# A change to a kernel

A Trainium2 kernel in raw Bass. Each change is traced through the code before it is run; then its result is given, and at the end why.

## The inputs

From the reference program:

~~~python
kernel_name = 'mk_xattn_ffn_d1_seqx_r4_6466b8'
~~~

The reference program's inputs, by name, type and shape:

~~~text
x: float32 [16, 128, 512]
ctx_2048: float32 [16, 128, 512]
L0_xattn_Wq: float32 [512, 512]
L0_xattn_Wk: float32 [128, 512]
L0_xattn_Wv: float32 [128, 512]
L0_xattn_Wfc: float32 [512, 512]
L0_xattn_bfc: float32 [512]
L0_ffn_w_gating: float32 [2, 512, 2048]
L0_ffn_w_linear: float32 [2048, 512]
~~~

## The kernel

This version passes the check below. Parts that the changes do not touch are left out, as marked.

~~~python
from contextlib import ExitStack
import concourse.bass as bass
from concourse import mybir
F32 = mybir.dt.float32
F32R = mybir.dt.float32r
F16 = mybir.dt.float16
BF16 = mybir.dt.bfloat16
FP8 = mybir.dt.float8e4
ALU = mybir.AluOpType
ACT = mybir.ActivationFunctionType
AX_X = mybir.AxisListType.X
AX_XY = mybir.AxisListType.XY
P = 128
D = 512
KT = D // P
BATCHES = 16
SEQ = 128
NB = 2
TOK = NB * SEQ
NP = BATCHES // NB
RING = 4 * NB
HEADS, GROUPS, HD = 32, 8, 16
HPG = HEADS // GROUPS
PAIRS = GROUPS // 2
HIDDEN = 2048
HT = HIDDEN // P
EPS = 1e-5
FP8_MAX = 240.0
QUARTER = HD ** -0.5
TILES = NB * GROUPS
LAG = 3
PBUF = LAG + 1
P32BUF = 3
# ... lines 34 to 39 stand in the diff
MAX_ROWS = 2
SROWS = 96
SGROUPS = HPG
NSG = NB * SGROUPS
UH = 4
UPB = HT // UH
W_KV, W_Q, W_FC, W_GATE, W_LIN = 0, 1, 3, 5, 5 + HT
CHUNKS = W_LIN + HT // 2
STAGES = 3
W_PLACE = ["q0", "q1", "q2", "st0", "st1", "p0", "p1", "st2", "x4", "x6", "g0", "g1"]
W_AHEAD, W_FREE = 2, len(W_PLACE)
W_PLACE += ["st0", "st1", "st2", "x4", "x6", "g0", "g1", "st0", "st1"]
W_PLACE += [("st2", "x6", "st0", "st1")[n % 4] for n in range(CHUNKS - W_LIN)]
W_DVE = [8, 10, 12, 14, 16, 18, 20] + list(range(W_LIN, CHUNKS, 2))
W_CLAMPED = [c for c in range(W_GATE, CHUNKS) if c not in W_DVE]
CLAMP_SLOTS = ((2, 5, 8, 10, 12, 14, 16), (3, 5, 8, 11))
DVE_SLOTS = ((3, 5, 7, 9, 11, 13, 15), (3, 5, 8, 11))
W_PARTS = (1, 1, 1, 1, 1)
WARM = 28
SLOTS = TILES + LAG + 1
# ... lines 60 to 70 stand in the diff
           False: dict(turn=0, project=(4, 5, 6, 7), residual=8, rstd=8, norm=9, turn2=13)}
def up_batches(p):
    if p < 0:
        return []
    got = [b for b in (NB * p - 1, NB * p) if b >= 0]
    return got + [NB * p + 1] if p == NP - 1 else got
def down_slots(p):
    got = up_batches(p - 1)
    return list(zip((0, GROUPS + 1) if len(got) > 1 else (GROUPS + 1,), got))
def units_through(p):
    return UPB * sum(len(up_batches(r)) for r in range(p + 1))
# ... lines 82 to 88 stand in the diff
    seq = [(("X", 0, 0), "G0"), (("X", 0, 1), "G1"), (("K", 0), "A0"), (("V", 0), "A1"),
           (("Q", 0, 0), "T0"), (("Q", 0, 1), "T1")]
    for g, name in enumerate("OAGO"):
        seq += pair(("S", 0, 0, g), name)
    seq += [(("M", 0, 0), "T0")]
    for g, name in enumerate("AGAG"):
        seq += pair(("S", 0, 1, g), name)
    for p in range(NP):
        q = p + 1
        if q < NP:
            seq += [(("K", q), "A0"), (("V", q), "A1")]
        seq += [(("M", p, 1), "A0")]
        if q < NP:
            seq += [(("X", q, 0), "A1"), (("X", q, 1), "A0"), (("Q", q, 0), "A1"), (("Q", q, 1), "A0")]
            for i in range(NB):
                for g in range(SGROUPS):
                    seq += pair(("S", q, i, g), "T" if early_group(q, i, g) else "A")
# ... lines 106 to 112 left out
def xattn_ffn_kernel(nc, x_d, ctx_d, w_d, bfc_d, out_d):
    ctx = ExitStack()
    with ctx:
        def sb(name, shape, dt):
            return ctx.enter_context(nc.sbuf_tensor(name, shape, dt))
        def sem(name):
            return ctx.enter_context(nc.semaphore(name))
        wk = sb("wk", [P, 2, KT, P], F32R)
        wv = sb("wv", [P, KT, 2, P], F32R)
        wq = sb("wq", [P, 2, KT, D], F32R)
        wfc = sb("wfc", [P, 2, KT, D], F32R)
        wgate8 = sb("wgate8", [P, HT, KT, 2, P], FP8)
        wlin8 = sb("wlin8", [P, HT, D], FP8)
        bias = sb("bias", [P, D], F32)
# ... lines 127 to 133 left out
        xr = sb("xr", [P, RING, D], F32)
# ... lines 135 to 137 left out
        xn = sb("xn", [P, NB, D], F32)
# ... lines 139 to 144 left out
        vt = sb("vt", [P, 2, NB, GROUPS, VW], BF16)
# ... lines 146 to 156 left out
        ao = sb("ao", [P, NB, D], F32)
        aoT = sb("aoT", [P, 2, KT, P], F32R)
        xn2 = sb("xn2", [P, NB, D], FP8)
# ... lines 160 to 162 left out
        gate = sb("gate", [P, 2, UH * SEQ], BF16)
        ff = sb("ff", [P, 2, UH * SEQ], BF16)
        prod = sb("prod", [P, 2, UH * SEQ], BF16)
        act8 = sb("act8", [P, NB, HT, SEQ], FP8)
        bn1 = sb("bn1", [P, NB, 6], F32)
        mv1 = sb("mv1", [P, NB, 2], F32)
        var1 = sb("var1", [P, NB], F32)
        rstd1 = sb("rstd1", [P, NB], F32)
        bn2 = sb("bn2", [P, NB, 6], F32)
        mv2 = sb("mv2", [P, NB, 2], F32)
        var2 = sb("var2", [P, NB], F32)
        rstd2 = sb("rstd2", [P, NB], F32)
        pairs = {name: ctx.enter_context(nc.psum_tensor(f"banks_{name}", [P, 2, D], F32)) for name in "ATOG"}
        A, T, O, G = ([pairs[name][:, n, :] for n in range(2)] for name in "ATOG")
        bank_named = {f"{name}{n}": pair[n] for name, pair in (("A", A), ("T", T), ("O", O), ("G", G)) for n in range(2)}
        up_bank = [(G[0], G[1]), (O[0], O[1])]
        x_in = [sem(f"x_in{r}") for r in range(RING)]
        c_in = sem("c_in")
        w_in = {name: sem(f"w_in_{name}") for name in dict.fromkeys(W_PLACE)}
        b_in = sem("b_in")
        k_masked, k_stacked, k_masked_first = sem("k_masked"), sem("k_stacked"), sem("k_masked_first")
        q_stacked = [sem(f"q_stacked{h}") for h in range(PAIRS)]
        m_stacked = [sem(f"m_stacked{i}") for i in range(NB)]
        stored = [sem(f"stored{r}") for r in range(RING)]
        parity_ok, filled, consts, sel_in, zeroed, ident8_ok = (
            sem("parity_ok"), sem("filled"), sem("consts"), sem("sel_in"), sem("zeroed"), sem("ident8_ok"))
        w_hi, w_clamp, w_cast, w_conv = sem("w_hi"), sem("w_clamp"), sem("w_cast"), sem("w_conv")
        w_lo = [sem(f"w_lo{c}") for c in range(W_GATE)]
        wk_lo = sem("wk_lo")
        c_hi, c_lo = sem("c_hi"), sem("c_lo")
        stat1, mv1_ok, var1_ok, rstd1_ok, xn_ok = (
            sem("stat1"), sem("mv1_ok"), sem("var1_ok"), sem("rstd1_ok"), sem("xn_ok"))
        xT_done, xT_hi, xT_lo = sem("xT_done"), sem("xT_hi"), sem("xT_lo")
        k_done, k_hi, k_lo = sem("k_done"), sem("k_hi"), sem("k_lo")
        v_done, v_half, v_sum, v_hi, v_rest, v_mid, v_ok = (
# ... lines 198 to 203 stand in the diff
        aoT_done, aoT_hi, aoT_lo, fc_done = sem("aoT_done"), sem("aoT_hi"), sem("aoT_lo"), sem("fc_done")
        x1_ok, stat2, mv2_ok, var2_ok, rstd2_ok, xn2_ok, x2T_done, x2T_ok = (
            sem("x1_ok"), sem("stat2"), sem("mv2_ok"), sem("var2_ok"), sem("rstd2_ok"), sem("xn2_ok"),
            sem("x2T_done"), sem("x2T_ok"))
        gate_done, ff_done, ff_ok, gelu_ok, prod_ok, act_ok = (
            sem("gate_done"), sem("ff_done"), sem("ff_ok"), sem("gelu_ok"), sem("prod_ok"), sem("act_ok"))
        lin_done, out_ok = sem("lin_done"), sem("out_ok")
        def tok(i):
            return slice(i * SEQ, (i + 1) * SEQ)
        def chunk_place(c):
            name = W_PLACE[c]
            if name[0] == "s":
# ... lines 216 to 219 left out
            return xr[:, r:r + 2, :].rearrange("p b n -> p (b n)")
# ... lines 221 to 233 left out
        def bank_free(key):
# ... lines 235 to 238 left out
                return v_sum, q + 1
            if kind == "X":
                return xT_lo, NB * q + key[2] + 1
            if kind == "Q":
                return q_lo, 2 * q + key[2] + 1
            if kind == "S":
                return max_ok, NSG * q + SGROUPS * key[2] + key[3] + 1
            return mrow_ok, NB * q + key[2] + 1
        def bank_of(*key):
            return bank_named[BANK_AT[key]]
        def group_banks(q, i, g):
            return pairs[BANK_AT["S", q, i, g, 0][0]]
# ... lines 251 to 263 stand in the diff
            return G[0]
        block = ctx.enter_context(nc.Block())
        @block.sync
        def _(sp):
            def load_chunk(c):
                before = [e for e in range(c) if W_PLACE[e] == W_PLACE[c]]
                if before:
                    sp.wait_ge(*chunk_free(before[-1]))
                sp.dma_start(chunk_place(c), w_d[c]).then_inc(chunk_in(c)[0], 16)
            def load_x(q):
                for b in (NB * q, NB * q + 1):
                    r = b % RING
                    if b >= RING:
                        sp.wait_ge(stored[r], 16 * (b // RING))
                    elif f"x{r - r % 2}" in W_PLACE:
                        sp.wait_ge(*chunk_free(last_of(f"x{r - r % 2}")))
                    sp.dma_start(xr[:, r, :], x_d[b]).then_inc(x_in[r], 16)
# ... lines 281 to 284 left out
            def mask_k(q):
                sp.wait_ge(k_hi, 2 * (q + 1))
                sp.wait_ge(s_done, NSG * q)
# ... lines 288 to 290 left out
            def stack_k(q, hp):
                if hp == 0:
                    sp.wait_ge(k_lo, 2 * (q + 1))
                    if q >= 2:
                        sp.wait_ge(st_done, TILES * (q - 1))
                for slot, part in enumerate((0, 0, 1)):
                    sp.dma_start(ks[32 * slot:32 * slot + 32, q % 2, hp, :, :].bitcast(F32),
                                 khl[32 * hp:32 * hp + 32, part, :, :].bitcast(F32)).then_inc(k_stacked, 16)
            def stack_q(q, hp):
                if hp == (0 if q else PAIRS // 2):
                    sp.wait_ge(q_lo, 2 * (q + 1))
                    if q:
                        sp.wait_ge(st_done, TILES * q)
# ... lines 304 to 308 left out
                for slot, part in enumerate((0, 1, 0)):
                    sp.dma_start(qs[32 * slot:32 * slot + 32, hp, :, :].bitcast(F32),
                                 cq[32 * hp:32 * hp + 32, part, :, :].bitcast(F32)).then_inc(q_stacked[hp], 16)
# ... lines 312 to 316 left out
            def store(b):
                sp.wait_ge(out_ok, b + 1)
                sp.dma_start(out_d[b], xr[:, b % RING, :]).then_inc(stored[b % RING], 16)
# ... lines 320 to 337 left out
            for p in range(NP):
                q = p + 1
                downs = up_batches(p - 1)
# ... lines 341 to 374 left out
            for b in up_batches(NP - 1):
                store(b)
            for r in range(RING):
                sp.wait_ge(stored[r], 16 * (BATCHES // RING))
        @block.tensor
        def _(pe):
# ... lines 381 to 387 left out
            def warm_up():
                pe.wait_ge(consts, 1)
                for _ in range(WARM):
                    pe.transpose(O[1][:, 0:P], ident[:, :], ident[:, :])
# ... lines 392 to 402 left out
            def project_v(q, b):
# ... lines 404 to 408 left out
                for k in range(KT):
                    for part in (1, 0):
                        mm = pe.matmul(out, cx[:, part, k, tok(b)], wv[:, k, :, :].rearrange("p a n -> p (a n)"),
                                       start=k == 0 and part == 1, stop=k == KT - 1 and part == 0)
                if b == NB - 1:
                    mm.then_inc(v_done, 1)
            def turn_x(q, i):
                if q == 0 and i == 0:
                    pe.wait_ge(consts, 1)
                pe.wait_ge(xn_ok, NB * q + i + 1)
                take_bank("X", q, i)
                for k in range(KT):
                    mm = pe.transpose(bank_of("X", q, i)[:, k * P:(k + 1) * P], xn[:, i, k * P:(k + 1) * P], ident[:, :])
                mm.then_inc(xT_done, 1)
# ... lines 423 to 436 left out
            def scores(q, i, j):
# ... lines 438 to 441 left out
                if early_group(q, i, j):
                    pe.wait_ge(phi_ok, TILES * q)
# ... lines 444 to 451 left out
            def turn_max(q, i):
                pe.wait_ge(max_ok, NSG * q + SGROUPS * (i + 1))
# ... lines 454 to 457 left out
                elif q:
                    pe.wait_ge(phi_ok, TILES * q)
                pe.transpose(m_bank(q, i)[:, 0:P], mneg[:, i, :].bitcast(F32), ident[:, :]).then_inc(mT_done, 1)
            def scores_t(p, n):
# ... lines 462 to 470 left out
                if n >= 2:
                    pe.wait_ge(phi_ok, TILES * p + n - 1)
                elif p >= 2:
                    if n == 0:
                        pe.wait_ge(x2T_ok, NB * (p - 1) + 1)
                    else:
                        pe.wait_ge(x1_ok, NB * (p - 1) + 1)
                elif p == 1:
                    pe.wait_ge(phi_ok, TILES * p - 1 + n)
                rows = slice(0, SROWS + MAX_ROWS)
                pe.matmul(T[n % 2][:, :], ks[rows, p % 2, g // 2, g % 2, tok(i)], qs[rows, g // 2, :, tok(i)],
                          start=True, stop=True).then_inc(st_done, 1)
            def weigh_values(p, n):
# ... lines 484 to 487 left out
                if n % 2 == 0:
                    if m >= 2:
                        pe.wait_ge(ao_ok, SUMS * p + m - 1)
                    elif p:
                        pe.wait_ge(gelu_ok, units_through(p - 1))
                        pe.wait_ge(ff_ok, units_through(p - 1))
                pe.wait_ge(plo_ok, TILES * p + n + 1)
                for j in range(HPG):
                    c = (HPG * (n % 2) + j) * VW
                    out = O[m % 2][:, c:c + VW]
                    pe.matmul(out, plo[:, (TILES * p + n) % PBUF, j * SEQ:(j + 1) * SEQ], vt[:, p % 2, i, g, :],
                              start=True, stop=False)
                    mm = pe.matmul(out, phi[:, (TILES * p + n) % PBUF, j * SEQ:(j + 1) * SEQ], vt[:, p % 2, i, g, :],
                                   start=False, stop=True)
                mm.then_inc(pv_done, 1)
            def turn_out(b):
                p = b // NB
# ... lines 505 to 513 stand in the diff
                for k in range(KT):
                    mm = pe.transpose(chain_banks(b)[0][:, k * P:(k + 1) * P], ao[:, b % NB, k * P:(k + 1) * P], ident[:, :])
                mm.then_inc(aoT_done, 1)
            def project_out(b, lo, hi):
                if lo == 0:
                    if b == 0:
                        pe.wait_ge(*chunk_free(W_FC))
                        pe.wait_ge(*chunk_free(W_FC + 1))
                    if b == BATCHES - 1:
                        pe.wait_ge(x1_ok, b)
                    elif not chain_in_e(b):
                        pe.wait_ge(phi_ok, TILES * (b // NB + 1))
                        if b // NB + 1 < NP:
                            pe.wait_ge(max_ok, early_done(b // NB + 1))
                    pe.wait_ge(aoT_lo, b + 1)
                for k in range(lo, hi):
                    mm = three(chain_banks(b)[1][:, :], [aoT[:, h, k, :] for h in range(2)],
                               [wfc[:, h, k, :] for h in range(2)], k == 0, k == KT - 1)
                if hi == KT:
                    mm.then_inc(fc_done, 1)
            def turn_x2(b):
                if b == 0:
# ... lines 536 to 541 stand in the diff
                                   start=True, stop=True)
                mm.then_inc(x2T_done, 1)
            def up(p, k, part):
                b, v = up_batches(p)[k // UPB], k % UPB
                u = UPB * b + v
                out = up_bank[u % 2][part]
                if part == 0:
                    if b == 0:
                        for c in range(W_GATE + UH * v, W_GATE + UH * (v + 1)):
                            pe.wait_ge(*chunk_free(c))
                    if v == 0:
                        pe.wait_ge(x2T_ok, b + 1)
                if k >= 2:
                    pe.wait_ge(ff_ok if part else gelu_ok, u - 1)
                elif k == 1:
# ... lines 557 to 562 stand in the diff
                                       start=kk == 0, stop=kk == KT - 1)
                mm.then_inc(ff_done if part else gate_done, 1)
            def down(b, lo, hi):
                if lo == 0:
                    pe.wait_ge(act_ok, UPB * (b + 1))
                    if b == BATCHES - 1:
                        pe.wait_ge(out_ok, b - 1)
                    elif b >= BATCHES - 3:
                        pe.wait_ge(mrow_ok, BATCHES)
                    else:
                        if b % NB or b == 0:
                            pe.wait_ge(gelu_ok, units_through((b + 1) // NB) - 1)
# ... lines 575 to 608 left out
            for g in range(2, SGROUPS):
                scores(0, 0, g)
            turn_max(0, 0)
            for g in range(SGROUPS):
                scores(0, 1, g)
            for p in range(NP):
                first, q = p == 0, p + 1
                downs = down_slots(p)
                chain, c_b = CHAIN_E[first], max(0, NB * p - 1)
                early = 0
                for n in range(SLOTS):
                    if n < TILES:
# ... lines 621 to 626 stand in the diff
                        if at <= n < at + GROUPS:
                            down(b, 2 * (n - at), 2 * (n - at) + 2)
                    if q < NP:
                        prepare(q, n)
                    if n == S_MAX:
                        turn_max(p, 1)
                    for k in range(KT):
                        if n == chain["project"][k]:
                            project_out(c_b, k, k + 1)
                    if n == (chain["turn2"] if q < NP else LAST_TURN2):
                        turn_x2(c_b)
                    if q < NP:
                        for g in range(early, early + S_EARLY.get(n, 0)):
                            scores(q, 0, g)
                        early += S_EARLY.get(n, 0)
# ... lines 642 to 649 stand in the diff
                        turn_max(q, 0)
                    up(p, k, 0)
                    if p and k == 1:
                        project_out(c_b, 0, KT)
                    if p and k == 3:
                        turn_x2(c_b)
                    for g in range(early, early + S_UNITS[ups][k]):
                        scores(q, *divmod(g, SGROUPS))
                    early += S_UNITS[ups][k]
                    up(p, k, 1)
                    if first and k == M_UNIT_0:
                        turn_max(q, 0)
                    if p == NP - 1:
                        if k == 4:
                            project_out(c_b + 1, 0, KT)
                        if k == 7:
                            turn_x2(c_b + 1)
                            down(c_b - 1, 0, HT)
            down(BATCHES - 2, 0, HT)
            down(BATCHES - 1, 0, HT)
        @block.scalar
        def _(act):
# ... lines 672 to 678 left out
            def chunk_cast(c):
                act.wait_ge(w_clamp, W_CLAMPED.index(c) + 1)
                act.activation(chunk_fp8(c), chunk_place(c), ACT.Copy, saturate=False).then_inc(w_cast, 1)
# ... lines 682 to 710 left out
            def xT_high(q, i):
                act.wait_ge(xT_done, NB * q + i + 1)
# ... lines 713 to 725 left out
            def weights(p, n):
                e = TILES * p + n
# ... lines 728 to 734 left out
                act.activation(p32[:, e % P32BUF, :], T[n % 2][:, :], ACT.Exp, scale=QUARTER).then_inc(p32_ok, 1)
                if e >= PBUF:
                    act.wait_ge(pv_done, e - PBUF + 1)
                act.activation(phi[:, e % PBUF, :], T[n % 2][:, :], ACT.Exp, scale=QUARTER).then_inc(phi_ok, 1)
            def out_hi(b):
                act.wait_ge(aoT_done, b + 1)
                if b:
                    act.wait_ge(fc_done, b)
                act.copy(aoT[:, 0, :, :], chain_banks(b)[0][:, :].rearrange("p (k n) -> p k n", k=KT)).then_inc(aoT_hi, 1)
            def x2_out(b):
                act.wait_ge(x2T_done, b + 1)
                if b >= NB:
                    act.wait_ge(ff_done, UPB * (b - 1))
                act.activation(x2T[:, b % NB, :, :], chain_banks(b)[2][:, :].rearrange("p (k n) -> p k n", k=KT), ACT.Copy,
                               saturate=False).then_inc(x2T_ok, 1)
            def gate_out(u):
                act.wait_ge(gate_done, u + 1)
                if u >= 2:
                    act.wait_ge(prod_ok, u - 1)
                act.activation(gate[:, u % 2, :], up_bank[u % 2][0][:, :], ACT.Gelu_apprx_tanh).then_inc(gelu_ok, 1)
            def ff_out(u):
                act.wait_ge(ff_done, u + 1)
                act.copy(ff[:, u % 2, :], up_bank[u % 2][1][:, :]).then_inc(ff_ok, 1)
# ... lines 758 to 761 left out
            def select_rows(b):
# ... lines 763 to 765 left out
                act.copy(ks[SROWS:P, b, :, :, :], sel.broadcast_to([P - SROWS, PAIRS, 2, TOK])).then_inc(sel_in, 1)
            def identity_fp8():
                act.activation(ident8[:, :], ident[:, :], ACT.Copy, saturate=False).then_inc(ident8_ok, 1)
# ... lines 769 to 780 left out
            def stack_first(hp):
# ... lines 782 to 786 left out
                for slot, part in enumerate((0, 1, 0)):
                    act.dma_start(qs[32 * slot:32 * slot + 32, hp, :, :].bitcast(F32),
                                  cq[32 * hp:32 * hp + 32, part, :, :].bitcast(F32)).then_inc(q_stacked[hp], 16)
# ... lines 790 to 819 left out
            clamped = list(W_CLAMPED[W_AHEAD:])
            for p in range(NP):
                first, q = p == 0, p + 1
                chain, c_b = CHAIN_E[first], max(0, NB * p - 1)
                for n in range(SLOTS):
                    if n < TILES:
                        weights(p, n)
                    if n == S_MAX:
                        max_rows(p, 1)
                    if first and n == SLOTS - 2:
                        select_rows(1)
                    if p < 2 and n - 2 in CLAMP_SLOTS[p]:
# ... lines 832 to 837 stand in the diff
                        if n == S_K[1]:
                            keys_hi(q)
                        if n == S_V[1]:
                            values_half(q)
                        if n == S_V[1] + 1:
                            values_hi(q)
                        for i in range(NB):
                            if n == S_X[i]:
                                xT_high(q, i)
                        if n == S_V[1] + 3:
                            values_mid(q)
                        for h in range(2):
                            if n == S_Q[first][4 * h + 3]:
                                queries_hi(q, h)
                    if n == TILES - 1:
                        gelu_table()
                ups = len(up_batches(p)) * UPB
# ... lines 855 to 862 stand in the diff
                        max_rows(q, 0)
                    gate_out(u)
                    if p and k == 3:
                        x2_out(c_b)
                    ff_out(u)
                    if first and k == M_UNIT_0:
                        max_rows(q, 0)
                    if p == NP - 1 and k == 7:
                        x2_out(c_b + 1)
                    if q + 1 < NP and k in (ups - 3, ups - 2):
                        context_hi(q + 1, k - ups + 3)
                if q < NP:
                    exp_table()
        @block.vector
        def _(dve):
            def low(dst, src, high):
                return dve.tensor_tensor(dst, src, high.bitcast(F32), ALU.subtract)
# ... lines 880 to 886 left out
                weight_lo(c, [(w[:, 1, rows, :], chunk_place(c).rearrange("p (k n) -> p k n", k=2), w[:, 0, rows, :])])
            def chunk(c):
                dve.wait_ge(*chunk_in(c))
                dve.tensor_scalar(chunk_fp8(c), chunk_place(c), FP8_MAX, -FP8_MAX, ALU.min, ALU.max,
                                  saturate=False).then_inc(w_conv, 1)
            def norm_stats(q):
                for i in range(NB):
                    b = NB * q + i
                    dve.wait_ge(x_in[b % RING], 16 * (b // RING + 1))
                    dve.bn_stats(bn1[:, i, :], xr[:, b % RING, :]).then_inc(stat1, 1)
                for i in range(NB):
                    dve.wait_ge(stat1, NB * q + i + 1)
# ... lines 899 to 908 stand in the diff
                rows = slice(2 * h, 2 * h + 2)
                dve.wait_ge(c_hi, 2 * q + h + 1)
                low(cx[:, 1, rows, :], cin[:, rows, :], cx[:, 0, rows, :]).then_inc(c_lo, 1)
            def keys_lo(q):
                dve.wait_ge(k_hi, 2 * (q + 1))
                for a in range(2):
                    dve.scalar_tensor_tensor(khl[:, 1, a, :], bank_of("K", q)[:, 0:TOK], parity[:, a:a + 1],
                                             khl[:, 0, a, :].bitcast(F32), ALU.mult, ALU.subtract).then_inc(k_lo, 1)
            def values_sum(q):
                dve.wait_ge(v_half, q + 1)
                dve.tensor_tensor(vsum[:, :, :], bank_of("V", q)[:, :].rearrange("p (b a n) -> p b a n", b=NB, a=2)[:, :, 0, :],
# ... lines 920 to 929 left out
            def maxima(q, i, j):
                dve.wait_ge(s_done, NSG * q + SGROUPS * i + j + 1)
# ... lines 932 to 934 left out
                dve.tensor_reduce(dst[:, :, :, j].rearrange("p a r -> p r a"),
                                  group_banks(q, i, j)[:, :, :].rearrange("p h (r a k) -> p (h r) a k", r=2, a=2),
                                  AX_X, ALU.max, negate=True).then_inc(max_ok, 1)
            def orec(b):
                return O[b][:, UHEADS * VW:UHEADS * VW + UHEADS].rearrange("p (h o) -> p h o", o=1)
            def sums(p, m):
                b = m % 2
                o = O[b][:, 0:UHEADS * VW].rearrange("p (h c) -> p h c", h=UHEADS)
                dve.wait_ge(pv_done, TILES * p + 2 * m + 2)
                dve.reciprocal(orec(b), o[:, :, VW - 1:VW]).then_inc(orec_ok, 1)
                dve.wait_ge(orec_ok, SUMS * p + m + 1)
                dve.tensor_reduce(osum[:, b, :].rearrange("p (h d) -> p h d", h=UHEADS),
                                  o[:, :, 0:VPARTS * HD].rearrange("p h (a d) -> p h d a", a=VPARTS),
                                  AX_X, ALU.add).then_inc(osum_ok, 1)
            def divide(p, m):
# ... lines 950 to 954 left out
                dve.tensor_tensor(ao[:, i, u * P:(u + 1) * P].rearrange("p (h d) -> p h d", h=UHEADS),
                                  osum[:, b, :].rearrange("p (h d) -> p h d", h=UHEADS),
                                  orec(b).broadcast_to([P, UHEADS, HD]),
                                  ALU.mult).then_inc(ao_ok, 1)
            def out_lo(b):
                dve.wait_ge(aoT_hi, b + 1)
                low(aoT[:, 1, :, :], chain_banks(b)[0][:, :].rearrange("p (k n) -> p k n", k=KT), aoT[:, 0, :, :]).then_inc(aoT_lo, 1)
            def residual(b):
                i = b % NB
                x1 = xr[:, b % RING, :]
                dve.wait_ge(xb_ok, b + 1)
                dve.wait_ge(fc_done, b + 1)
                dve.tensor_tensor(x1, x1, chain_banks(b)[1][:, :], ALU.add).then_inc(x1_ok, 1)
                dve.wait_ge(x1_ok, b + 1)
                dve.bn_stats(bn2[:, i, :], x1).then_inc(stat2, 1)
                dve.wait_ge(stat2, b + 1)
                dve.bn_aggr(mv2[:, i, :], bn2[:, i, :]).then_inc(mv2_ok, 1)
                dve.wait_ge(mv2_ok, b + 1)
                dve.tensor_scalar(var2[:, i:i + 1], mv2[:, i, 1:2], EPS, None, ALU.add).then_inc(var2_ok, 1)
            def norm2_apply(b):
                i = b % NB
                dve.wait_ge(rstd2_ok, b + 1)
                if b >= NB:
# ... lines 978 to 983 stand in the diff
                dve.tensor_tensor(prod[:, u % 2, :], gate[:, u % 2, :], ff[:, u % 2, :], ALU.mult).then_inc(prod_ok, 1)
            def act_fp8(u):
                b, v = divmod(u, UPB)
                if b >= NB and v == 0:
                    dve.wait_ge(lin_done, b - 1)
                dve.wait_ge(prod_ok, u + 1)
                dve.tensor_scalar(act8[:, b % NB, UH * v:UH * (v + 1), :].rearrange("p h n -> p (h n)"), prod[:, u % 2, :],
                                  FP8_MAX, -FP8_MAX, ALU.min, ALU.max, saturate=False).then_inc(act_ok, 1)
            def finish(b):
                x1 = xr[:, b % RING, :]
                dve.wait_ge(lin_done, b + 1)
# ... lines 995 to 1005 left out
            for i in range(NB):
                norm_apply(0, i)
# ... lines 1008 to 1022 left out
            for p in range(NP):
                first, q = p == 0, p + 1
                chain, c_b = CHAIN_E[first], max(0, NB * p - 1)
                downs = down_slots(p)
                early = 0
                for n in range(SLOTS + 1):
                    m, odd = divmod(n - LAG - 1, 2)
                    if q < NP and n < SLOTS:
                        for g in range(early, early + M_EARLY.get(n, 0)):
                            maxima(q, 0, g)
                        early += M_EARLY.get(n, 0)
                    for at, b in downs:
                        if n == at + GROUPS:
                            finish(b)
                    if odd and 0 <= m < SUMS:
# ... lines 1038 to 1047 stand in the diff
                        if n == S_K[1] + 1:
# ... lines 1049 to 1057 stand in the diff
                            if n == S_Q[first][4 * h + 3] + 1:
                                queries_lo(q, h)
                    if odd and 0 <= m < SUMS:
                        divide(p, m)
                    if p < 2 and n in DVE_SLOTS[p]:
# ... lines 1063 to 1072 stand in the diff
                        early = sum(S_EARLY.values())
                    if p and k == 2:
                        norm2_apply(c_b)
                    if p == NP - 1 and k == 5:
                        out_lo(c_b + 1)
                    for g in range(early, early + S_UNITS[ups][k]):
# ... lines 1079 to 1086 stand in the diff
                    if p == NP - 1 and k == 6:
                        residual(c_b + 1)
# ... lines 1089 to 1096 stand in the diff
        @block.gpsimd
        def _(pool):
            def norm_rstd(q):
                pool.wait_ge(var1_ok, q + 1)
                pool.tensor_tensor(rstd1[:, :], var1[:, :], half_neg[:, :], ALU.pow).then_inc(rstd1_ok, 1)
            def norm2_rstd(b):
                i = b % NB
                pool.wait_ge(var2_ok, b + 1)
                pool.tensor_tensor(rstd2[:, i:i + 1], var2[:, i:i + 1], half_neg[:, 0:1], ALU.pow).then_inc(rstd2_ok, 1)
            def context_lo(q, h):
                rows = slice(2 * h, 2 * h + 2)
                pool.wait_ge(c_hi, 2 * q + h + 1)
                pool.tensor_tensor(cx[:, 1, rows, :], cin[:, rows, :], cx[:, 0, rows, :].bitcast(F32), ALU.subtract).then_inc(c_lo, 1)
            def values_rest(q):
                pool.wait_ge(v_hi, q + 1)
                pool.tensor_tensor(vrest[:, :, :].rearrange("p b (g d) -> p b g d", g=GROUPS),
                                   vsum[:, :, :].rearrange("p b (g d) -> p b g d", g=GROUPS),
                                   vt[:, q % 2, :, :, 0:HD], ALU.subtract).then_inc(v_rest, 1)
            def values_low(q):
                pool.wait_ge(v_mid, q + 1)
                pool.tensor_tensor(vt[:, q % 2, :, :, 2 * HD:3 * HD], vrest[:, :, :].rearrange("p b (g d) -> p b g d", g=GROUPS),
                                   vt[:, q % 2, :, :, HD:2 * HD], ALU.subtract).then_inc(v_ok, 1)
            def weights_lo(p, n):
                e = TILES * p + n
                pool.wait_ge(phi_ok, e + 1)
                pool.tensor_tensor(plo[:, e % PBUF, :], p32[:, e % P32BUF, :], phi[:, e % PBUF, :],
                                   ALU.subtract).then_inc(plo_ok, 1)
            def add_bias(q, i):
                x1 = xr[:, (NB * q + i) % RING, :]
                if q == 0 and i == 0:
                    pool.wait_ge(b_in, 16)
                pool.wait_ge(xn_ok, NB * q + i + 1)
                pool.tensor_tensor(x1, x1, bias[:, :], ALU.add).then_inc(xb_ok, 1)
            def weight_low(c, dst, src, high):
                pool.wait_ge(w_hi, c + 1)
                pool.tensor_tensor(dst, src, high.bitcast(F32), ALU.subtract).then_inc(w_lo[c], 1)
# ... lines 1133 to 1144 stand in the diff
            pool.memset(ident[:, :], 0.0).then_inc(filled, 1)
            pool.memset(max_sel[:, :, :], 0.0).then_inc(filled, 1)
            pool.memset(half_neg[:, :], -0.5)
            pool.wait_ge(filled, 2)
            pool.affine_select(out=ident[:, :], in_=ident[:, :], compare_op=ALU.not_equal, fill=1.0, base=0,
                               pattern=[[-1, P]], channel_multiplier=1).then_inc(filled, 1)
            pool.wait_ge(filled, 3)
            rows = max_sel[SROWS:P, :, :]
            pool.affine_select(out=rows, in_=rows, compare_op=ALU.not_equal, fill=1.0, base=0,
                               pattern=[[-1, 2], [0, P]], channel_multiplier=1).then_inc(filled, 1)
            pool.wait_ge(filled, 4)
            pool.memset(mneg[:, :, :].bitcast(F32), 0.0).then_inc(consts, 1)
            pool.memset(vt[:, :, :, :, VW - 1:VW], 1.0)
# ... lines 1158 to 1162 left out
            for i in range(NB):
                add_bias(0, i)
# ... lines 1165 to 1170 left out
            for h in range(2):
                context_lo(1, h)
            clamped = list(W_CLAMPED[W_AHEAD:])
            for p in range(NP):
                first, q = p == 0, p + 1
                chain, c_b = CHAIN_E[first], max(0, NB * p - 1)
                for n in range(SLOTS):
                    if n < TILES:
                        weights_lo(p, n)
                    if q < NP:
                        if n == S_NORM:
                            norm_rstd(q)
                        if n == S_V[1] + 2:
                            values_rest(q)
                        if n == S_V[1] + 4:
# ... lines 1186 to 1209 stand in the diff
    import concourse.bacc as bacc
    from concourse.bass_utils import run_bass_kernel_spmd
    def host(name):
        return np.asarray(inputs[name])
    x = host("x")
    ctx = host("ctx_2048").reshape(NP, TOK, KT, P).transpose(0, 3, 2, 1)
    wk = host("L0_xattn_Wk").T.reshape(KT, P, P).transpose(1, 0, 2)
    wv = host("L0_xattn_Wv").T.reshape(KT, P, P).transpose(1, 0, 2)
    wq = host("L0_xattn_Wq").reshape(GROUPS, HPG, HD, KT, P).transpose(4, 3, 1, 0, 2)
    wfc = host("L0_xattn_Wfc").T.reshape(KT, P, D).transpose(1, 0, 2)
    gate = host("L0_ffn_w_gating").reshape(2, KT, P, HT, P).transpose(3, 2, 1, 0, 4)
    lin = host("L0_ffn_w_linear").reshape(HT // 2, 2, P, D).transpose(0, 2, 1, 3)
    w = np.concatenate([
# ... lines 1223 to 1225 left out
        gate.reshape(HT, P, CHUNK),
# ... lines 1227 to 1232 left out
    out = nc.dram_tensor("out", (BATCHES, SEQ, D), F32, kind="ExternalOutput").ap()
# ... lines 1234 to 1236 left out
~~~

## The check

Each version is built for the chip and then run in the instruction-level simulator with its race detector on. The run must end, and the outputs must be finite and agree with the reference within bounds. A version can fail by a data race, a semaphore race, a deadlock, NaN or inf, wrong values, a read of memory that it has not written, or a refusal by the build. The simulator fills memory that was never written with NaN and refuses most reads of bytes that still belong to an earlier tile. The race detector takes semaphore waits and drains, with what follows from them, as order. Queue order serves between TensorE's matmuls and transposes, except in the row-tile case below; on another engine it does not order a compute instruction's write after an earlier compute instruction's read, whatever the distance. It also counts as data races, when nothing orders them, two engines on one PSUM bank and 32-partition quadrant, reads included; two matmuls from different row tiles of one tiling mode into one bank and quadrant; and two Pool instructions in which different Q7 cores both read or both write the same 16 partitions, the cores being counted from each operand's start partition. A wait on an engine's compute instruction covers its earlier compute instructions. Most reads of SBUF or PSUM bytes last written under another tensor's name are refused, padding included.

## Change 1, to the kernel above

~~~diff
--- before.py
+++ after.py
@@ -34,6 +34,7 @@
 VPARTS = 3
 VW = VPARTS * HD + 1
 UHEADS = 2 * HPG
+ROOTS = UHEADS * VW + UHEADS
 USES = HEADS // UHEADS
 SUMS = NB * USES
 CHUNK = 1024
@@ -60,11 +61,11 @@
 S_MAX = 3
 S_K, S_V, S_X = (0, 1), (2, 3), (5, 6)
 S_Q = {True: tuple(range(7, 15)), False: tuple(range(8, 16))}
-M_UNIT, M_UNIT_0 = 5 / 8, 2
+M_UNIT, M_UNIT_0 = 4 / 8, 2
 S_EARLY = {17: 1, 18: 1}
 M_EARLY = {18: 1}
 S_UNITS = {4: (2, 2, 1, 1), 8: (1, 1, 1, 1, 1, 1, 0, 0), 12: (0,) * 12}
-BIAS_SLOT = (5, 8)
+EVEN_TURN = 15
 S_NORM = 0
 LAST_TURN2 = 14
 CHAIN_E = {True: dict(turn=13, project=(14, 14, 15, 15), residual=16, rstd=16, norm=16, turn2=18),
@@ -82,7 +83,7 @@
 def chain_in_e(b):
     return b == 0 or (b % NB == 1 and b < BATCHES - 1)
 def early_group(q, i, g):
-    return q > 0 and i == 0 and g == 0
+    return q > 0 and i == 0 and g == 1
 def bank_sequence():
     def pair(key, name):
         return [(key + (side,), f"{name}{side}") for side in range(2)]
@@ -198,6 +199,7 @@
             sem("v_done"), sem("v_half"), sem("v_sum"), sem("v_hi"), sem("v_rest"), sem("v_mid"), sem("v_ok"))
         q_done, q_hi, q_lo = sem("q_done"), sem("q_hi"), sem("q_lo")
         xb_ok = sem("xb_ok")
+        root1_ok, root2_ok = sem("root1_ok"), sem("root2_ok")
         s_done, max_ok, mT_done, mrow_ok = sem("s_done"), sem("max_ok"), sem("mT_done"), sem("mrow_ok")
         st_done, p32_ok, phi_ok, plo_ok = sem("st_done"), sem("p32_ok"), sem("phi_ok"), sem("plo_ok")
         pv_done, orec_ok, osum_ok, ao_ok = sem("pv_done"), sem("orec_ok"), sem("osum_ok"), sem("ao_ok")
@@ -251,13 +253,15 @@
         def m_bank(q, i):
             return T[1] if q and i == 0 else bank_of("M", q, i)
         def early_done(q):
-            return NSG * q + 1
+            return NSG * q + 2
         def project_source(q, part):
             if q == 0:
                 return ks[:, 1, :, :, :].rearrange("p (u h) a n -> p u (h a) n", u=2)[:, part, :, :]
             return cx[:, part, :, :]
         def chain_banks(b):
-            return (G[1], G[1], G[1]) if chain_in_e(b) else (T[0], T[1], T[0])
+            if chain_in_e(b):
+                return G[1], G[1], G[1]
+            return (G[1] if b % NB == 0 else T[0]), T[1], T[0]
         def lin_bank(b):
             if b >= BATCHES - 3:
                 return A[b % 2]
@@ -505,9 +509,7 @@
                 if b == BATCHES - 1:
                     pe.wait_ge(x2T_ok, b)
                 elif not chain_in_e(b):
-                    pe.wait_ge(phi_ok, TILES * (p + 1) - 1)
-                    if p + 1 < NP:
-                        pe.wait_ge(max_ok, early_done(p + 1))
+                    pe.wait_ge(x2T_ok, b)
                 elif b:
                     pe.wait_ge(ff_ok, units_through(p) - 1)
                 pe.wait_ge(ao_ok, USES * (b + 1))
@@ -536,6 +538,10 @@
                     pe.wait_ge(ident8_ok, 1)
                 if chain_in_e(b):
                     pe.wait_ge(x1_ok, b + 1)
+                else:
+                    pe.wait_ge(phi_ok, TILES * (b // NB + 1) - 1)
+                    if b // NB + 1 < NP:
+                        pe.wait_ge(max_ok, early_done(b // NB + 1))
                 pe.wait_ge(xn2_ok, b + 1)
                 for k in range(KT):
                     mm = pe.matmul(chain_banks(b)[2][:, k * P:(k + 1) * P], xn2[:, b % NB, k * P:(k + 1) * P], ident8[:, :],
@@ -557,6 +563,8 @@
                     pe.wait_ge(ao_ok, SUMS * (p + 1) - 1 + part)
                 elif p:
                     pe.wait_ge(out_ok, up_batches(p - 1)[-1] + 1)
+                    if part:
+                        pe.wait_ge(aoT_lo, NB * p + 1)
                 for h in range(UH):
                     for kk in range(KT):
                         mm = pe.matmul(out[:, h * SEQ:(h + 1) * SEQ], wgate8[:, UH * v + h, kk, part, :], x2T[:, b % NB, kk, :],
@@ -621,6 +629,8 @@
                         scores_t(p, n)
                     if n == chain["turn"]:
                         turn_out(c_b)
+                    if p and n == EVEN_TURN:
+                        turn_out(NB * p)
                     if n >= LAG and n - LAG < TILES:
                         weigh_values(p, n - LAG)
                     for at, b in downs:
@@ -642,8 +652,6 @@
                 ups = len(up_batches(p)) * UPB
                 c_b = NB * p
                 for k in range(ups):
-                    if p and k == 0:
-                        turn_out(c_b)
                     if p == NP - 1 and k == 4:
                         turn_out(c_b + 1)
                     if p and q < NP and k == int(M_UNIT * ups):
@@ -832,6 +840,8 @@
                         chunk_cast(clamped.pop(0))
                     if n == chain["turn"]:
                         out_hi(c_b)
+                    if p and n == EVEN_TURN:
+                        out_hi(NB * p)
                     if n == (chain["turn2"] if q < NP else LAST_TURN2):
                         x2_out(c_b)
                     if q < NP:
@@ -855,8 +865,6 @@
                 c_b = NB * p
                 for k in range(ups):
                     u = UPB * up_batches(p)[0] + k
-                    if p and k == 0:
-                        out_hi(c_b)
                     if p == NP - 1 and k == 4:
                         out_hi(c_b + 1)
                     if p and q < NP and k == int(M_UNIT * ups):
@@ -899,10 +907,21 @@
                     dve.bn_aggr(mv1[:, i, :], bn1[:, i, :]).then_inc(mv1_ok, 1)
                 dve.wait_ge(mv1_ok, NB * (q + 1))
                 dve.tensor_scalar(var1[:, :], mv1[:, :, 1], EPS, None, ALU.add).then_inc(var1_ok, 1)
+            def root(column):
+                return O[0][:, ROOTS + column:ROOTS + column + 1]
+            def roots_1(q):
+                dve.wait_ge(rstd1_ok, q + 1)
+                dve.tensor_copy(O[0][:, ROOTS:ROOTS + NB], rstd1[:, :]).then_inc(root1_ok, 1)
+            def roots_2(b):
+                dve.wait_ge(rstd2_ok, b + 1)
+                dve.tensor_copy(root(NB), rstd2[:, b % NB:b % NB + 1]).then_inc(root2_ok, 1)
+            def norm_apply_psum(q, i):
+                dve.wait_ge(root1_ok, q)
+                dve.wait_ge(xT_done, NB * (q - 1) + i + 1)
+                dve.scalar_tensor_tensor(xn[:, i, :], xr[:, (NB * q + i) % RING, :], mv1[:, i, 0:1],
+                                         root(i).broadcast_to([P, D]), ALU.subtract, ALU.mult).then_inc(xn_ok, 1)
             def norm_apply(q, i):
                 dve.wait_ge(rstd1_ok, q + 1)
-                if q:
-                    dve.wait_ge(xT_done, NB * (q - 1) + i + 1)
                 dve.tensor_scalar(xn[:, i, :], xr[:, (NB * q + i) % RING, :], mv1[:, i, 0:1], rstd1[:, i:i + 1],
                                   ALU.subtract, ALU.mult).then_inc(xn_ok, 1)
             def context_low(q, h):
@@ -978,6 +997,13 @@
                     dve.wait_ge(x2T_done, b - 1)
                 dve.tensor_scalar(xn2[:, i, :], xr[:, b % RING, :], mv2[:, i, 0:1], rstd2[:, i:i + 1],
                                   ALU.subtract, ALU.mult, saturate=False).then_inc(xn2_ok, 1)
+            def norm2_apply_psum(b):
+                i = b % NB
+                dve.wait_ge(root2_ok, (b + 1) // NB + 1)
+                if b >= NB:
+                    dve.wait_ge(x2T_done, b - 1)
+                dve.scalar_tensor_tensor(xn2[:, i, :], xr[:, b % RING, :], mv2[:, i, 0:1], root(NB).broadcast_to([P, D]),
+                                         ALU.subtract, ALU.mult, saturate=False).then_inc(xn2_ok, 1)
             def product(u):
                 dve.wait_ge(gelu_ok, u + 1)
                 dve.wait_ge(ff_ok, u + 1)
@@ -1038,10 +1064,13 @@
                         sums(p, m)
                     if n == chain["turn"] + 1:
                         out_lo(c_b)
+                    if p and n == EVEN_TURN + 1:
+                        out_lo(NB * p)
                     if n == chain["residual"]:
                         residual(c_b)
                     if n == chain["norm"] + 1:
-                        norm2_apply(c_b)
+                        roots_2(c_b)
+                        norm2_apply_psum(c_b)
                     if q < NP:
                         if n == S_NORM:
                             norm_stats(q)
@@ -1049,9 +1078,11 @@
                             keys_lo(q)
                         if n == S_V[1]:
                             values_sum(q)
+                        if n == S_NORM + 1:
+                            roots_1(q)
                         for i in range(NB):
                             if n == S_NORM + 2:
-                                norm_apply(q, i)
+                                norm_apply_psum(q, i)
                             if n == S_X[i] + 1:
                                 xT_low(q, i)
                         for h in range(2):
@@ -1063,10 +1094,7 @@
                         chunk(late.pop(0))
                 ups = len(up_batches(p)) * UPB
                 u0, c_b = UPB * up_batches(p)[0], NB * p
-                on_pool = q < NP
                 for k in range(ups):
-                    if p and k == 0:
-                        out_lo(c_b)
                     if q < NP and k == 0:
                         for g in range(early, sum(S_EARLY.values())):
                             maxima(q, 0, g)
@@ -1079,8 +1107,7 @@
                         maxima(q, *divmod(g, SGROUPS))
                     early += S_UNITS[ups][k]
                     if k:
-                        if not on_pool:
-                            product(u0 + k - 1)
+                        product(u0 + k - 1)
                         act_fp8(u0 + k - 1)
                     if p and k == 1:
                         residual(c_b)
@@ -1089,8 +1116,7 @@
                         norm2_apply(c_b + 1)
                     if p == NP - 1 and k == 8:
                         finish(BATCHES - 3)
-                if not on_pool:
-                    product(u0 + ups - 1)
+                product(u0 + ups - 1)
                 act_fp8(u0 + ups - 1)
             finish(BATCHES - 2)
             finish(BATCHES - 1)
@@ -1133,12 +1159,6 @@
             def square_low(c, w, h):
                 rows = slice(2 * h, 2 * h + 2)
                 weight_low(c, w[:, 1, rows, :], chunk_place(c).rearrange("p (k n) -> p k n", k=2), w[:, 0, rows, :])
-            def product(u):
-                pool.wait_ge(gelu_ok, u + 1)
-                pool.wait_ge(ff_ok, u + 1)
-                if u >= 2:
-                    pool.wait_ge(act_ok, u - 1)
-                pool.tensor_tensor(prod[:, u % 2, :], gate[:, u % 2, :], ff[:, u % 2, :], ALU.mult).then_inc(prod_ok, 1)
             def chunk_clamp(c):
                 pool.wait_ge(*chunk_in(c))
                 pool.tensor_scalar(chunk_place(c), chunk_place(c), FP8_MAX, -FP8_MAX, ALU.min, ALU.max).then_inc(w_clamp, 1)
@@ -1186,24 +1206,16 @@
                             values_low(q)
                     if p < 2 and n in CLAMP_SLOTS[p]:
                         chunk_clamp(clamped.pop(0))
-                    for i in range(NB):
-                        if p and n == BIAS_SLOT[i]:
-                            add_bias(p, i)
                     if n == chain["rstd"]:
                         norm2_rstd(c_b)
-                ups = len(up_batches(p)) * UPB
-                u0 = UPB * up_batches(p)[0]
-                for k in range(ups):
-                    if q < NP and k:
-                        product(u0 + k - 1)
-                    if p and k == 1:
-                        norm2_rstd(NB * p)
-                    if q + 1 < NP and k == ups - 1:
-                        context_lo(q + 1, 0)
+                if p:
+                    norm2_rstd(NB * p)
                 if q < NP:
-                    product(u0 + ups - 1)
+                    for i in range(NB):
+                        add_bias(q, i)
                 if q + 1 < NP:
-                    context_lo(q + 1, 1)
+                    for h in range(2):
+                        context_lo(q + 1, h)
             norm2_rstd(BATCHES - 1)
 def kernel(**inputs):
     import numpy as np
~~~

### Trace

1. The hunks, in order.
- `ROOTS = UHEADS * VW + UHEADS` = 8·49 + 8 = 400.
- `M_UNIT` 5/8 → 4/8; `BIAS_SLOT` goes; `EVEN_TURN = 15`.
- `early_group` moves to g == 1 (banks T); g = 0 now uses A.
- New semaphores `root1_ok`, `root2_ok`.
- `early_done` = NSG·q + 2; `chain_banks` puts the even batches' transpose in G[1].
- `turn_out` of even b waits `x2T_ok` b; the `phi_ok`/`max_ok` waits move to `turn_x2`.
- `up` with k = 0, part 1, waits `aoT_lo` NB·p + 1.
- `turn_out`, `out_hi`, `out_lo` of batch 2p move to slots 15, 15, 16.
- New DVE `roots_1`, `roots_2`, `norm_apply_psum`, `norm2_apply_psum`, using O[0] columns 400..402; `norm_apply` loses its `xT_done` wait.
- `product` always runs on DVE; the Pool version goes.
- Pool: `add_bias(q, i)`, `norm2_rstd(2p)`, `context_lo` follow the slot loop.

2. Layout and legality of the root columns. `weigh_values` writes columns 0..391 (8 heads × 49), `orec` holds 392..399, the roots 400..402, all inside one 512-column bank. The copies write fp32, a 4-byte dtype. Each new `scalar_tensor_tensor` has one PSUM tensor input, `root(...).broadcast_to([P, D])`, and an SBUF pointer scalar. A `start=True` matmul clears bits and not data, so the roots survive the matmuls. Whether this builder takes `saturate=False` on `scalar_tensor_tensor`, the Trainium skill does not say. Counts: `roots_1(q)` makes `root1_ok` q for q = 1..7, the value waited for. `roots_2` runs for b = 0, 1, 3, ..., 13, giving 1, 2, 3, ..., 8; `(b + 1) // NB + 1` gives 1, 2, 3, ..., 8. Every root is written before its read.

3. Is O[0] free of TensorE while `roots_1` and `norm_apply_psum` use it? Take p = 0, q = 1.
- DVE slot 1: `roots_1(1)` waits `rstd1_ok` 2 and writes O[0][:, 400:402].
- DVE slot 2: `norm_apply_psum(1, i)` waits `root1_ok` 1 and `xT_done` i + 1, then reads O[0] for 512 elements, twice.
- PE slot 3: `weigh_values(0, 0)` writes `O[m % 2][:, c:c + VW]` with m = 0, all 128 partitions. With m < 2 and p = 0 the only printed wait is `plo_ok` 1. Slot 4: `weigh_values(0, 1)`, again O[0], waits `plo_ok` 2.

TensorE after DVE? `plo_ok` 1 comes from Pool's `weights_lo(0, 0)`, which waits `phi_ok` 1 and precedes `norm_rstd(1)`; it carries nothing from DVE's slots 1 and 2. `scores_t(0, 3)` and `scores_t(0, 4)` wait `phi_ok` 2 and 3, from ScalarE's slots 1 and 2. The first printed TensorE wait on `xn_ok` 3 is `turn_x(1, 0)`, at S_X = 5. Lines 484 to 487 are unchanged, so they cannot name `root1_ok`; what they wait on is left out.

DVE after TensorE? `rstd1_ok` 2 follows `var1_ok` 2 and Pool's slot 0; `xT_done` 1 and 2 belong to the prologue; `keys_lo(1)` reaches only the K projection of slots 0 and 1. The first DVE wait on `pv_done` is `sums(0, 0)` at n = 5.

The Trainium skill, "PSUM — Partial Sum Buffer", states that two engines collide on one bank and quadrant even at disjoint columns. The check counts that as a race. No printed line orders these accesses either way: a TensorE write against a DVE write and two DVE reads of O[0].

4. The same place on later trips. For p = 1..6, `weigh_values(p, 0)` also waits `gelu_ok` and `ff_ok` at `units_through(p - 1)`, both ScalarE counts of the previous phase, so the gap of step 3 repeats. Against ScalarE the roots are safe: the last `product` on DVE waits `gelu_ok` u + 1, covering `gate_out`'s read of O[0]. For p = 7 there is no q and no `roots_1`.

5. `roots_2` and `norm2_apply_psum`. p = 0, slot 17: `sums(0, 6)` runs first in that slot and waits `pv_done` 14, the last write of O[0] (tiles 12, 13). The next write is `up(0, 1, 0)`, which waits `ao_ok` 7, from `divide(0, 6)`, later in slot 17 than the roots. That trip is closed. For p ≥ 1 the slot is 10. `sums(p, 2)` and `divide(p, 2)` run at slot 9. `weigh_values(p, 8)` at PE slot 11 writes O[0] (m = 4) after `ao_ok` 8p + 3, which is `divide(p, 2)`, issued before slot 10. `turn_x2`, with its `xn2_ok` wait, comes at slot 13 or 14. A second unordered pair on O[0] stands here, met from p = 1 to p = 7.

6. The even transpose in G[1]. p = 1, b = 2, slot 15: waits `x2T_ok` 2 (`x2_out(1)`, ScalarE slot 13, the last reader of G[1]) and `ao_ok` 12 (`divide(1, 3)`, DVE slot 11). For p = 7, `turn_x2(13)` and `x2_out(13)` are at slot 14, still ahead of 15. `out_hi(2)` waits `fc_done` 2, from slots 4..7. `out_lo(2)` at DVE slot 16 raises `aoT_lo` to 3, the value that `up(1, 0, 1)` waits for before writing G[1]. Batch order of `aoT_done` stays 0, 1, 2, .... No cycle and no open access shows.

7. The T banks. `scores(q, 0, 1)` at slot 18 waits `phi_ok` TILES·q. `project_out(2p)` into T[1] and `turn_x2(2p)` into T[0] both wait `max_ok` 8q + 2, that group's `maxima`, issued at DVE unit k = 0. `turn_max(q, 0)` into T[1] now comes at k = 4; `turn_x2` at k = 3 has waited `xn2_ok` 2p + 1, which follows `residual`'s read of T[1]. Its `max_ok` 8q + 4 arrives at DVE unit 1. Group 0 in A goes through `take_bank`, whose body is left out.

8. `product` on DVE has no `act_ok` wait. `product(u)` overwrites the slot read by `act_fp8(u - 2)`. Between them `act_fp8(u - 1)` waits `prod_ok` u, an increment of a later DVE instruction, which covers that read. `gate_out` keeps `prod_ok` u − 1.

9. Pool. `add_bias(q, i)` waits `xn_ok` 2q + i + 1, incremented by `norm_apply_psum`; `xb_ok` still reaches 16 in batch order, ahead of `residual(2q)`. `norm2_rstd(2p)` waits `var2_ok` 2p + 1 from DVE unit 1, which no longer needs Pool's `product`. The only printed remaining call of `norm_apply` has q = 0, where the dropped wait never applied.

10. Weighing. Counts and waits in steps 6 to 9 balance, so a deadlock is not expected. A refusal of the new `scalar_tensor_tensor` forms is possible but rests on no printed rule. The lack of order in step 3 holds on every schedule and is met at p = 0, before the pair of step 5. The run should stop on a PSUM bank conflict in O[0] between `weigh_values(0, 0)` or `(0, 1)` and `roots_1(1)` / `norm_apply_psum(1, i)`.

Verdict before the run: it fails with a data race (chance of passing: 7 in 100).

### Result

The version failed with a data race.

~~~text
PsumBankConflict: PSUM bank conflict (core 0): PE WRITE(banks_O) and the earlier DVE WRITE(banks_O) both use PSUM bank 4, partitions 0-31, and nothing orders them: the earlier instruction is DVE instruction #34 and engine PE is only synchronized with DVE instructions through #27.
Prior Instruction I-7502 : DVE TensorCopy wait:S[rstd1_ok]>=2 out=[dt.float32@banks_O_set+400:[[1024, 128], [1, 2]]] in=[dt.float32@rstd1_set:[[2, 128], [1, 2]]]  update:S[root1_ok]++1
Current Instruction I-670 :  PE Matmult wait:S[plo_ok]>=1 out=[dt.float32@banks_O_set:[[1024, 128], [1, 49]]] in=[dt.bfloat16@vt_set:[[1568, 128], [1, 49]], dt.float16@plo_set:[[2048, 128], [1, 128]]] start_tensor_calc=True stop_tensor_calc=False tile_size=(128, 128) tile_position=(0, 0) 
~~~

## Trying a fix

Step 3 found this fault: the prior TensorCopy, DVE #34, is `roots_1(1)`, and the current Matmult with `plo_ok` >= 1 is `weigh_values(0, 0)`, while PE knows DVE only through #27. A repair that keeps the roots in `O[0]` can hold TensorE back until both root reads end; step 5's pair at tile 8 can be closed the same way.

~~~diff
--- before.py
+++ after.py
@@ -496,4 +496,8 @@
                         pe.wait_ge(gelu_ok, units_through(p - 1))
                         pe.wait_ge(ff_ok, units_through(p - 1))
+                if n == 0 and p + 1 < NP:
+                    pe.wait_ge(xn_ok, NB * (p + 2))
+                if n == GROUPS and p:
+                    pe.wait_ge(xn2_ok, NB * p)
                 pe.wait_ge(plo_ok, TILES * p + n + 1)
                 for j in range(HPG):
~~~

`xn_ok` 2(p + 2) comes from the second `norm_apply_psum(q, i)`, after both reads of `O[0]`. `xn2_ok` 2p comes from `norm2_apply_psum(2p - 1)`, before tile 8. Their printed producers need only TensorE work before slots 3 and 11, so no cycle shows. Left-out load placement could still close one, and the bank moves, with `take_bank` left out, could hide a second fault. Both look less likely than a pass. Chance of passing: 77 in 100.

The patched version passed the check.

The run confirms that nothing in the check fails once both waits stand; the patched version was not run on a chip. The patch cures the fault: the roots stay in `O[0]`, and the printed waits close both directions. It gives up letting tile 0's weighing start before both `norm_apply_psum` calls, and tile 8's before `norm2_apply_psum`. The `xn2_ok` wait was not tested alone.

## Why change 1 failed

The rule comes from the check and from the Trainium skill, "PSUM — Partial Sum Buffer": two engines that access one bank and quadrant at the same time collide even at disjoint columns, and the check asks for an order between them. Before the change the two normalizations read their roots from SBUF, so DVE did not touch `O[0]` there.

A chip is exposed too. That page states that overlapping accesses raise `PSUM_COLLISION` (status 1004), that a colliding VectorE write is mostly dropped and that colliding reads mostly return wrong data. Whether these two instructions overlap in time on a chip is not run.

The trace in hindsight. The forecast was right. Step 3 decided it and holds. It rested partly on the left-out head of `weigh_values`; the message settles that nothing there orders the pair. Step 7 left group 0 to the unprinted `take_bank`; the patched version keeps that arrangement and passes. The doubt in steps 2 and 10 about `saturate=False` on `scalar_tensor_tensor` is settled, since the kernel built and the patched version keeps that form. The second pair of step 5 was not reported by the failing run, and no run tested it alone; the patched version orders it with the `xn2_ok` wait.

To carry over. When a change parks a value in spare columns of a PSUM bank that another engine also uses, check every new write and read against each access that another engine makes to that bank and quadrant, reads included, for a semaphore chain in one direction. Disjoint columns give no protection within a bank and quadrant.
